# A change to a kernel

A Trainium2 kernel in raw Bass. Each change is traced through the code before it is run; then its result is given, and at the end why.

## The inputs

From the reference program:

~~~python
kernel_name = 'mk_adaln_d1_jaxref_r8_f7d8bc'
~~~

The reference program's inputs, by name, type and shape:

~~~text
L0_attn_x: float32 [16, 512, 128]
L0_attn_Win: float32 [128, 256]
L0_attn_bin_: float32 [256]
L0_attn_Bp: float32 [256, 16]
L0_attn_Cp: float32 [16, 256]
L0_attn_Dp: float32 [256]
L0_attn_Wout: float32 [256, 128]
L0_attn_bout: float32 [128]
L0_ffn_Wr: float32 [128, 8]
L0_ffn_br: float32 [8]
L0_ffn_W1: float32 [8, 128, 512]
L0_ffn_b1: float32 [8, 512]
L0_ffn_g1: float32 [8, 512]
L0_ffn_be1: float32 [8, 512]
L0_ffn_W2: float32 [8, 512, 128]
L0_ffn_b2: float32 [8, 128]
L0_ffn_g2: float32 [8, 128]
L0_ffn_be2: float32 [8, 128]
L0_c: float32 [16, 128]
L0_wmod: float32 [128, 768]
~~~

## The kernel

This version passes the check below. Parts that the changes do not touch are left out, as marked.

~~~python
from contextlib import ExitStack
import concourse.bass as bass
from concourse import mybir
def adaln_ssm_moe_kernel(nc, x_in, win_in, bin_in, bp_in, cp_in, dp_in, wout_in, bout_in, wr_in, br_in,
                         w1_in, b1_in, g1_in, be1_in, w2_in, b2_in, g2_in, be2_in, c_in, wmod_in, out):
    F32, F32R, BF16 = mybir.dt.float32, mybir.dt.float32r, mybir.dt.bfloat16
    I32, U32 = mybir.dt.int32, mybir.dt.uint32
    ALU = mybir.AluOpType
    ACT = mybir.ActivationFunctionType
    AX = mybir.AxisListType.X
    B, L, D = x_in.shape
    P = 128
    J = L // P
    T = B * L
    NT = T // P
    DI, NS = bp_in.shape
    CI = DI // P
    E, _, F = w1_in.shape
    CF = F // P
    TOPK = 2
    EPS = 1e-5
    DECAY = 0.9
    REGION = T + P
    EXPERT_TILES = TOPK * NT + E - 1
    SPARE = E * REGION
    NSPARE = EXPERT_TILES - TOPK * NT
# ... lines 27 to 30 left out
    ROUND1 = (ROUND1_BATCHES * J * TOPK * P - E * (P - 1)) // P
    ROUND2 = EXPERT_TILES - ROUND1
    assert ROUND1 % 8 == 0 and GROUP_ENDS[-1] == B and max(ROUND1, ROUND2) <= P
    assert D == P and B % 8 == 0 and E * CF == 4 * J * TOPK
    x_v = x_in.rearrange("b l d -> (b l) d").rearrange("(n p) d -> p n d", p=P)
    out_v = out.rearrange("b l d -> (b l) d").rearrange("(n p) d -> p n d", p=P)
    rows_d = nc.dram_tensor("expert_rows", (SPARE + NSPARE * P, ROW), F32, kind="Internal").ap()
# ... lines 38 to 43 stand in the diff
            return ctx.enter_context(nc.sbuf_tensor(name, shape, dt))
        def sem(name):
            return ctx.enter_context(nc.semaphore(name))
        bank = [ctx.enter_context(nc.psum_tensor(f"bank{n}", [P, 512], F32)) for n in range(8)]
        X = sb("X", [P, NT, D])
# ... lines 49 to 57 stand in the diff
        wz = sb("wz", [P, CI, D])
# ... lines 59 to 69 left out
        RESULTS = 4
        y = [sb(f"y_{q}", [P, D]) for q in range(RESULTS)]
# ... lines 72 to 83 left out
        be1r = sb("be1r", [E * CF, P])
# ... lines 85 to 91 stand in the diff
        b1lo = sb("b1lo", [E, F], F32R)
        b1_parts = sb("b1_parts", [P, E, F], F32R)
        onesr = sb("onesr", [P, P], F32R)
        onesf = sb("onesf", [P, P])
        offs = sb("offs", [P, P], I32)
        ident = sb("ident", [P, P])
        before = sb("before", [P, P], BF16)
# ... lines 99 to 103 left out
        iota_ei = sb("iota_ei", [P, E], I32)
        base_e = sb("base_e", [P, E])
        token_i = sb("token_i", [P, NT], I32)
# ... lines 107 to 135 left out
        slot = [sb(f"slot_{k}", [P, J, TOPK], I32) for k in range(RING)]
# ... lines 137 to 139 left out
        cnt_i = sb("cnt_i", [P, GROUPS, E], I32)
        nt_i = sb("nt_i", [P, EE], I32)
# ... lines 142 to 144 left out
        jump = sb("jump", [P, EE])
# ... lines 146 to 152 stand in the diff
        own_row = sb("own_row", [P, 1])
        past = sb("past", [P, EE])
        hop = sb("hop", [P, EE])
        full = sb("full", [P, E + EE])
# ... lines 157 to 167 stand in the diff
        r = h1T
        rT = h2T
        stf = [sb(f"stf_{q}", [P, 6]) for q in range(2)]
        mve = [sb(f"mve_{q}", [P, 2, 2]) for q in range(2)]
# ... lines 172 to 175 left out
        sty = [sb(f"sty_{q}", [P, 6]) for q in range(2)]
# ... lines 177 to 182 stand in the diff
        Y_SLOTS = 8
# ... lines 184 to 191 left out
        EARLY = GROUP_ENDS[-2]
        EARLY_TURN = EXPERT_TILES // 8 + 1 - EARLY
        def tiles_for(b):
            return GROUP_ENDS[[b < end for end in GROUP_ENDS].index(True)] * J * TOPK + E - 1
        assert all(tiles_for(b) + 8 <= (EARLY_TURN + b - 1) * 8 for b in range(EARLY))
# ... lines 197 to 199 left out
        x_loaded = [sem(f"x_loaded{n}") for n in range(XL)]
# ... lines 201 to 208 stand in the diff
        pool_consts = sem("pool_consts")
        dve_setup, act_setup, pe_setup = sem("dve_setup"), sem("act_setup"), sem("pe_setup")
        gb_stored, gb_loaded, b1_stored = sem("gb_stored"), sem("gb_loaded"), sem("b1_stored")
        (n1_ready, t1_done, h1T_ready, xi0_done, xi1_done, xi0_ready, xi1_ready, z_done, u_done, skip_ready,
         scan_ready, mix_ready, mix_done) = [sem(n) for n in (
             "n1_ready", "t1_done", "h1T_ready", "xi0_done", "xi1_done", "xi0_ready", "xi1_ready", "z_done",
             "u_done", "skip_ready", "scan_ready", "mix_ready", "mix_done")]
        (x1_ready, n2_ready, t2_done, h2T_ready, back_done, logit_done, rows_ready, logit_ready, best_ready,
         besti_ready, hot_ready, hots_ready, carry_ready, rank_done, place_ready, placed_ready, slot_ready,
         hotsum_ready, ids_ready) = [sem(n) for n in (
# ... lines 219 to 221 left out
        mv_ready, ve_ready, guess_ready, nm_ready = [sem(n) for n in ("mv_ready", "ve_ready", "guess_ready", "nm_ready")]
        newton = [[sem(f"{what}{n}_ready") for what in ("sq", "hv", "rs")] for n in range(3)]
        stats_ready, first_stats_ready = sem("stats_ready"), sem("first_stats_ready")
        rows_stored = [sem(f"rows_stored{k}") for k in range(RING)]
        sums_done, sums_copied, sums_stored, sums_loaded, w2_ready = (
            sem("sums_done"), sem("sums_copied"), sem("sums_stored"), sem("sums_loaded"), sem("w2_ready"))
        count_done, counts_ready, table_step, spread_ready, spread_done, table_ready, padding_stored = (
            sem("count_done"), sem("counts_ready"), sem("table_step"), sem("spread_ready"), sem("spread_done"),
            sem("table_ready"), sem("padding_stored"))
        hrow_loaded = [sem(f"hrow_loaded{n}") for n in range(SLOTS)]
        (t3_done, h3hi_ready, h3lo_ready, h_done, r_ready, tr_done, rT_ready, y_done, stf_ready, v0_ready, v_ready, sty_ready,
         vg_ready, vs_ready, y_ready, target_ready) = [sem(n) for n in (
             "t3_done", "h3hi_ready", "h3lo_ready", "h_done", "r_ready", "tr_done", "rT_ready", "y_done", "stf_ready", "v0_ready",
             "v_ready", "sty_ready", "vg_ready", "vs_ready", "y_ready", "target_ready")]
        mve_ready, sde_ready, rse_ready = sem("mve_ready"), sem("sde_ready"), sem("rse_ready")
        results_stored = [sem(f"results_stored{n}") for n in range(RESULTS)]
        gate_ready = sem("gate_ready")
        y01_loaded = [sem(f"y01_loaded{n}") for n in range(Y_SLOTS)]
        y0g_ready, ysum_ready, ygb_ready, osum_done, o_ready = (
            sem("y0g_ready"), sem("ysum_ready"), sem("ygb_ready"), sem("osum_done"), sem("o_ready"))
        out_stored = sem("out_stored")
        half_gate_ready, early_gates_ready = sem("half_gate_ready"), sem("early_gates_ready")
        early_loaded = [sem(f"early_loaded{q}") for q in range(2)]
        early_y0g_ready, early_sum_ready, early_gb_ready, early_out_ready = (
            sem("early_y0g_ready"), sem("early_sum_ready"), sem("early_gb_ready"), sem("early_out_ready"))
        block = ctx.enter_context(nc.Block())
        PER = 16 * J * TOPK
        def on(i, n):
# ... lines 250 to 256 stand in the diff
        def norms(s):
            return slice(0 if on(s - 1, EXPERT_TILES) else 1, 2 if on(s - 4, EXPERT_TILES) else 1)
# ... lines 259 to 286 stand in the diff
        def wide(ap):
            return ap.rearrange("p (o d) -> p o d", o=1)
        def tiles(b):
            return bass.ds(b * J, J)
        @block.sync
        def _(sp):
# ... lines 293 to 304 left out
            sp.dma_start(br[:], br_in.rearrange("(o e) -> o e", o=1).broadcast_to([P, E])).then_inc(small_loaded, 16)
            sp.dma_start(g1r[:], g1_in.rearrange("e (c p) -> (e c) p", p=P)).then_inc(gains_loaded, 16)
            sp.dma_start(be1r[:], be1_in.rearrange("e (c p) -> (e c) p", p=P)).then_inc(gains_loaded, 16)
# ... lines 308 to 315 stand in the diff
                sp.dma_start(w1_raw[n % 2], w1_in[n * W1E:(n + 1) * W1E].rearrange("e p f -> p e f")).then_inc(w1_loaded[n % 2], 16)
# ... lines 317 to 319 left out
            sp.dma_start(b2_rows[0:1, :, :], b2_in.rearrange("(o e) d -> o e d", o=1)).then_inc(b2_loaded, 16)
            for n in range(2, XL):
                sp.dma_start(X[:, n * NX:(n + 1) * NX, :], x_v[:, n * NX:(n + 1) * NX, :]).then_inc(x_loaded[n], 16)
            for n in range(2, E // W1E):
                load_w1(n)
            sp.wait_ge(dve_setup, SETUP_GB)
# ... lines 326 to 334 stand in the diff
            sp.dma_start(b1_parts[0:1, :, :].bitcast(F32), b1hi[:].bitcast(F32)).then_inc(b1_stored, 16)
            sp.dma_start(b1_parts[1:2, :, :].bitcast(F32), b1lo[:].bitcast(F32)).then_inc(b1_stored, 16)
# ... lines 337 to 360 stand in the diff
            sp.wait_ge(counts_ready, 1)
# ... lines 362 to 370 stand in the diff
            for k in range(RING):
                sp.wait_ge(rows_stored[k], stored(B + k, k))
            def results_of(tiles_stored):
                for n in range(RESULTS):
                    sp.wait_ge(results_stored[n], 16 * ((tiles_stored + RESULTS - 1 - n) // RESULTS))
# ... lines 376 to 380 left out
                sp.dma_start(early01[b % 2], results_v[:, tiles(b), :]).then_inc(early_loaded[b % 2], 16)
# ... lines 382 to 395 stand in the diff
            def load_results(b, n):
# ... lines 397 to 410 left out
        def _(pool):
# ... lines 412 to 416 left out
            nc.gpsimd.memset(b2_rows, 0.0).then_inc(pool_consts, 1)
            nc.gpsimd.memset(b1_parts[:].bitcast(F32), 0.0).then_inc(pool_consts, 1)
            pool.wait_ge(pool_consts, 7)
            for n in range(E // W1E):
# ... lines 421 to 424 left out
                for m in range(PIECES):
                    cut = slice(m * width, (m + 1) * width)
                    nc.gpsimd.tensor_copy(W1hi[:, part, cut], w1_raw[n % 2][:, :, cut]).then_inc(w1hi_ready, 1)
                for m in range(PIECES):
                    cut = slice(m * width, (m + 1) * width)
                    pool.wait_ge(w1hi_ready, n * PIECES + m + 1)
                    ins = nc.gpsimd.tensor_tensor(W1lo[:, part, cut], w1_raw[n % 2][:, :, cut], W1hi[:, part, cut], ALU.subtract)
# ... lines 432 to 437 left out
            def store_rows(q, n):
                nc.gpsimd.indirect_dma_start(
                    out=rows_d, out_offset=bass.IndirectOffsetOnAxis(ap=slot[q][:, n // TOPK, n % TOPK:n % TOPK + 1], axis=0),
# ... lines 441 to 445 left out
            with pool.Fori(0, B // RING - 1) as four:
                for k in range(RING):
                    store_batch(four * RING + k, k)
# ... lines 449 to 460 stand in the diff
                pool.wait_ge(y_ready, i + 1)
                pool.nop(nofuse=True)
                nc.gpsimd.indirect_dma_start(
# ... lines 464 to 471 stand in the diff
                    pool.wait_ge(gb_loaded, 16)
                if b >= 2:
                    pool.wait_ge(early_out_ready, b - 1)
                nc.gpsimd.tensor_tensor(early_gb[b % 2], ysum[b % 2][:], gb_rows[:, b:b + 1, :].broadcast_to([P, J, D]),
                                        ALU.mult).then_inc(early_gb_ready, 1)
            def early_out_of(b):
# ... lines 478 to 503 stand in the diff
        @block.scalar
        def _(act):
            act.wait_ge(mod_loaded, 32)
            nc.scalar.activation(c_act[:], c_sb[:], ACT.Silu).then_inc(act_setup, 1)
            def split_b1():
                act.wait_ge(gains_loaded, 48)
# ... lines 510 to 512 left out
            def normalise(b, dst, x_tiles, rs_, nm_, ready):
                for j in range(J):
                    ins = nc.scalar.activation(dst[:, j:j + 1, :], X[:, bass.ds(b * J + j, 1), :], ACT.Identity,
# ... lines 516 to 518 left out
            def mixer_step(s, q, e, k):
# ... lines 520 to 527 left out
                if on(s - 2, B):
                    act.wait_ge(t2_done, s - 1)
                    nc.scalar.activation(h2T[q][:], bank[6][:], ACT.Identity, bias=mod[:, 3, bass.ds(s - 2, 1)],
                                         scale=mod[:, 4, bass.ds(s - 2, 1)]).then_inc(h2T_ready, 1)
# ... lines 532 to 534 left out
                if on(s, B):
                    act.wait_ge(u_done, s + 1)
                    nc.scalar.activation(skip[q][:], bank[4][:], ACT.Identity, bias=ga_bout[:, bass.ds(s, 1)],
                                         scale=mod[:, 2, bass.ds(s, 1)]).then_inc(skip_ready, 1)
                if isinstance(s, int) and s == -1:
                    act.wait_ge(dve_setup, SETUP_GB)
                if on(s + 1, B):
                    act.wait_ge(t1_done, s + 2)
                    nc.scalar.activation(h1T[1 - q][:], bank[0][:], ACT.Identity, bias=mod[:, 0, bass.ds(s + 1, 1)],
                                         scale=mod[:, 1, bass.ds(s + 1, 1)]).then_inc(h1T_ready, 1)
# ... lines 545 to 557 left out
            def early_y0g(b, j):
                if b == 0 and j == 0:
                    act.wait_ge(early_gates_ready, 1)
                if j == 0:
                    act.wait_ge(early_loaded[b % 2], b // 2 * 16 + 16)
                    if b >= 2:
# ... lines 564 to 570 stand in the diff
                    nc.scalar.activation(h3hi[1 - q][:], bank[7 - q][:, 0:P], ACT.Copy).then_inc(h3hi_ready, 1)
                if on(s, EXPERT_TILES):
                    act.wait_ge(h_done, s + 1)
                    nc.scalar.activation(r[q][:], bank[1 + q][:], ACT.Relu).then_inc(r_ready, 1)
                if on(s - 3, EXPERT_TILES):
                    act.wait_ge(v0_ready, s - 2)
                    if on(s - 5, EXPERT_TILES):
                        act.wait_ge(vg_ready, s - 4)
                    nc.scalar.activation(v[1 - q][:], v0[1 - q], ACT.Relu).then_inc(v_ready, 1)
                if on(s - 1, EXPERT_TILES):
                    act.wait_ge(tr_done, s)
                    nc.scalar.activation(rT[1 - q][:], bank[3 * q][:], ACT.Copy).then_inc(rT_ready, 1)
                if on(s - 6, EXPERT_TILES):
                    act.wait_ge(vg_ready, s - 5)
                    act.wait_ge(rse_ready, s - 2)
                    if on(s - 6 - VS, EXPERT_TILES):
                        act.wait_ge(y_ready, s - 5 - VS)
                    nc.scalar.activation(vs[(n - 6) % VS], vg[q][:], ACT.Copy, scale=rse[q][:, 1:2]).then_inc(vs_ready, 1)
                if on(s - 1, EXPERT_TILES) or on(s - 4, EXPERT_TILES):
                    both = norms(s)
                    act.wait_ge(mve_ready, s)
                    nc.scalar.activation(sde[q][:, both], mve[q][:, both, 1], ACT.Sqrt, bias=eps[:]).then_inc(sde_ready, 1)
# ... lines 593 to 599 stand in the diff
            nc.scalar.activation(gate[:, 1, late], lead[:, late], ACT.Sigmoid, scale=-1.0).then_inc(gate_ready, 1)
# ... lines 601 to 622 left out
        def _(dve):
# ... lines 624 to 693 left out
            def round1_table():
# ... lines 695 to 698 left out
                link(vec.tensor_scalar(jump[:, 0:E], nt_f[:, 0:E], -float(P), float(REGION), ALU.mult, ALU.add))
                spread_table(E)
                link(vec.scalar_tensor_tensor(hop[:, 0:E], full[:, E:2 * E], float(ROUND1), ends[:, 0:E], ALU.add, ALU.subtract))
                link(vec.scalar_tensor_tensor(full[:, 0:E], hop[:, 0:E], 0.0, full[:, E:2 * E], ALU.max, ALU.min))
            def round2_table():
# ... lines 704 to 706 left out
                link(vec.tensor_scalar(cnt[:], cnt_i[:].rearrange("p g e -> p (g e)"), float(P - 1), None, ALU.add))
# ... lines 708 to 711 left out
                link(vec.scalar_tensor_tensor(
                    begin_row[:, 0:EE].rearrange("p (g e) -> p g e", e=E), full[:, 0:EE].rearrange("p (g e) -> p g e", e=E), float(P),
                    base_e[:].rearrange("p (o e) -> p o e", o=1).broadcast_to([P, GROUPS, E]), ALU.mult, ALU.add))
                link(vec.tensor_tensor(step_of[:], begin_row[:, 1:EE + 1], begin_row[:, 0:EE], ALU.subtract))
                link(vec.scalar_tensor_tensor(jump[:], nt_f[:], -float(P), step_of[:], ALU.mult, ALU.add))
                spread_table(EE)
# ... lines 718 to 726 stand in the diff
                both = slice(0 if on(s - 1, B) else J, 2 * J if on(s + 2, B) else J)
# ... lines 728 to 730 left out
                if on(a, B):
                    dve.wait_ge(z_done, s)
                    vec.tensor_tensor_scan(scan[p][:], decay[:], bank[3][:], 0.0, ALU.mult, ALU.add).then_inc(scan_ready, 1)
                if on(b, B):
                    dve.wait_ge(x_loaded[b * XL // B], 16)
                    for j in range(J):
                        ins = vec.bn_stats(st[q][:, J + j, :], X[:, bass.ds(b * J + j, 1), :])
                    ins.then_inc(first_stats_ready, 1)
                if on(c, B):
                    dve.wait_ge(logit_done, c + 1)
                    vec.tensor_tensor(logit[p][:], bank[7][:, 0:J * E].rearrange("p (j e) -> p j e", j=J),
                                      br[:].rearrange("p (o e) -> p o e", o=1).broadcast_to([P, J, E]),
                                      ALU.add).then_inc(logit_ready, 1)
                if on(a, B):
                    dve.wait_ge(skip_ready, s)
                    dve.wait_ge(scan_ready, s)
                    vec.scalar_tensor_tensor(mixT[p][:], scan[p][:], mod[:, 2, bass.ds(a, 1)], skip[p][:],
                                             ALU.mult, ALU.add).then_inc(mix_ready, 1)
# ... lines 749 to 767 left out
                if on(c, B):
# ... lines 769 to 778 left out
                    vec.tensor_tensor(hots[p][:], hot[p][:, :, 0, :], hot[p][:, :, 1, :], ALU.add).then_inc(hots_ready, 1)
                    vec.tensor_copy(rows[k3][:, :, D + 1], besti[p][:, :, 0]).then_inc(ids_ready, 1)
                if on(a, B):
                    xa = X[:, tiles(a), :]
                    dve.wait_ge(mix_done, s)
                    vec.tensor_tensor(xa, xa, bank[5][:].rearrange("p (j d) -> p j d", j=J), ALU.add).then_inc(x1_ready, 1)
# ... lines 785 to 810 left out
                if on(c, B):
                    dve.wait_ge(hots_ready, c + 1)
                    vec.tensor_reduce(hotsum[p][:], hots[p][:].rearrange("p j e -> p e j"), axis=AX,
                                      op=ALU.add).then_inc(hotsum_ready, 1)
                if any_norm:
                    dve.wait_ge(mv_ready, s + 3)
                    vec.tensor_scalar(ve[q][:, both], mv[q][:, both, 1], EPS, None, ALU.add).then_inc(ve_ready, 1)
                if any_norm:
# ... lines 819 to 823 left out
                    vec.tensor_scalar(rs[q][:, both].bitcast(I32), ve[q][:, both].bitcast(I32), -0.5, float(0x5F3759DF),
                                      ALU.mult, ALU.add).then_inc(guess_ready, 1)
# ... lines 826 to 828 left out
                if on(c, B):
# ... lines 830 to 834 left out
                    vec.tensor_tensor(place[p][:], bank[7][:, J * E:2 * J * E].rearrange("p (j e) -> p j e", j=J),
                                      base_e[:].rearrange("p (o e) -> p o e", o=1).broadcast_to([P, J, E]),
                                      ALU.add).then_inc(place_ready, 1)
                square(1)
                if on(c, B):
                    dve.wait_ge(hotsum_ready, c + 1)
                    vec.tensor_tensor(carry[:], carry[:], hotsum[p][:], ALU.add).then_inc(carry_ready, 1)
                times_v(1)
                if on(c, B):
                    dve.wait_ge(place_ready, c + 1)
                    vec.tensor_tensor(placed[p][:], hot[p][:],
                                      place[p][:].rearrange("p j (o e) -> p j o e", o=1).broadcast_to([P, J, TOPK, E]),
# ... lines 847 to 849 left out
                if on(c, B):
                    dve.wait_ge(placed_ready, c + 1)
                    with nc.allow_low_precision(reason="one whole number below 2**24 and zeros"):
                        vec.tensor_reduce(slot[k3][:], placed[p][:], axis=AX, op=ALU.add).then_inc(slot_ready, 1)
                times_v(2)
                refine(2)
                if any_norm:
                    dve.wait_ge(newton[2][2], s + 3)
                    vec.scalar_tensor_tensor(nm[q][:, both], mv[q][:, both, 0], -1.0, rs[q][:, both], ALU.mult,
# ... lines 859 to 865 stand in the diff
                                                       means[:, bass.ds(e - 2 + q, 1), :], ALU.mult, ALU.subtract)
                    ins.then_inc(w2_ready, 1)
                if isinstance(s, int) and s == 1:
                    dve.wait_ge(sums_done, 1)
                    dve.wait_ge(b2_loaded, 16)
                    for half in range(2):
                        part = slice(half * E // 2, (half + 1) * E // 2)
                        ins = vec.tensor_tensor(w2_sums[:, part, :], bank[6 + half][0:2, :].rearrange("k (e d) -> k e d", d=D),
                                                b2_rows[:, part, :], ALU.add)
# ... lines 875 to 884 left out
            mark(vec.tensor_reduce(ccol[:], cpT[:], axis=AX, op=ALU.add))
# ... lines 886 to 890 left out
            assert done[0] == SETUP_MIX
# ... lines 892 to 913 stand in the diff
                    if on(s - 7, EXPERT_TILES):
# ... lines 915 to 922 stand in the diff
                    vec.tensor_tensor(h3lo[p][:], bank[6 + p][:, 0:P], h3hi[p][:], ALU.subtract).then_inc(h3lo_ready, 1)
# ... lines 924 to 931 left out
                if on(s - 4, EXPERT_TILES):
                    dve.wait_ge(sty_ready, s - 3)
                    dve.nop(nofuse=True)
                    ins = vec.bn_aggr(mve[q][:, 1, :], sty[q][:])
                if on(s - 3, EXPERT_TILES):
                    target_of(s - 3, (n - 3) % SLOTS, not on(s - 3 - SLOTS, EXPERT_TILES))
                if on(s - 1, EXPERT_TILES):
                    dve.wait_ge(stf_ready, s)
                    dve.nop(nofuse=True)
                    ins = vec.bn_aggr(mve[q][:, 0, :], stf[p][:])
# ... lines 942 to 944 left out
                if b is not None and n % 2 == 1:
# ... lines 946 to 950 left out
                if isinstance(s, int) and s == 2:
                    dve.wait_ge(spread_done, 2)
                    write_table(bank[5], ROUND1, EXPERT_TILES)
                    dve.wait_ge(table_ready, 2)
            def early_gates():
                part = slice(0, EARLY * J)
                dve.wait_ge(half_gate_ready, 1)
                vec.tensor_scalar(gate[:, 1, part], gate[:, 0, part], -0.5, 0.5, ALU.mult, ALU.add)
                vec.tensor_scalar(gate[:, 0, part], gate[:, 0, part], 0.5, 0.5, ALU.mult, ALU.add).then_inc(early_gates_ready, 1)
            def early_sum(b, j):
# ... lines 961 to 963 left out
                ins = vec.scalar_tensor_tensor(ysum[b % 2][:, j, :], early01[b % 2][:, j, D:2 * D],
# ... lines 965 to 971 stand in the diff
            def sums(m):
                q, n, b = m % 2, m % Y_SLOTS, EARLY + m
                dve.wait_ge(y0g_ready, m + 1)
                for j in range(J):
                    ins = vec.scalar_tensor_tensor(ysum[q][:, j, :], y01[n][:, j, D:2 * D], gate[:, 1, b * J + j:b * J + j + 1],
                                                   y0g[q][:, j, :], ALU.mult, ALU.add)
# ... lines 978 to 981 left out
                vec.tensor_tensor(ygb[m % YGB][:], ysum[q][:], gb_rows[:, b:b + 1, :].broadcast_to([P, J, D]),
# ... lines 983 to 986 left out
        def _(pe):
# ... lines 988 to 999 left out
            def gains():
                pe.wait_ge(gains_loaded, 48)
                tr(bank[5][:, 0:E * CF], g1r[:], ident[0:E * CF, 0:E * CF])
                tr(bank[5][:, E * CF:2 * E * CF], be1r[:], ident[0:E * CF, 0:E * CF]).then_inc(pe_setup, 1)
            def sums_of(experts):
                pe.wait_ge(dve_setup, SETUP_SUMS)
                pe.wait_ge(w2_loaded, 16)
# ... lines 1007 to 1081 left out
            pe.wait_ge(w2_ready, B)
# ... lines 1083 to 1096 stand in the diff
                        pe.wait_ge(r_ready, s - 1)
                    mm(h, onesr[:], b1_parts[:, bass.ds(e, 1), :], start=True, stop=False)
# ... lines 1099 to 1111 stand in the diff
                        pe.wait_ge(v0_ready, s - 3)
                    for ch in range(CF):
                        ins = mm(acc, rT[q][:, ch * P:(ch + 1) * P], W2[:, bass.ds(e2 * CF + ch, 1), :],
                                 start=(ch == 0), stop=(ch == CF - 1))
                    ins.then_inc(y_done, 1)
                if isinstance(s, int) and s == 1:
                    pe.wait_ge(spread_ready, 2)
# ... lines 1119 to 1125 stand in the diff
                    pe.wait_ge(o_ready, m - YGB + 1)
# ... lines 1127 to 1137 left out
def kernel(**inputs):
# ... lines 1139 to 1143 left out
    for name in _INS:
        a = _np.ascontiguousarray(inputs[name])
        arrays[f"in_{name}"] = a
        args.append(nc.dram_tensor(f"in_{name}", a.shape, mybir.dt.from_np(a.dtype), kind="ExternalInput").ap())
    shape = tuple(inputs['L0_attn_x'].shape)
    args.append(nc.dram_tensor("out_x", shape, mybir.dt.float32, kind="ExternalOutput").ap())
# ... lines 1150 to 1152 left out
~~~

## The check

Each version is built for the chip and then run in the instruction-level simulator with its race detector on. The run must end, and the outputs must be finite and agree with the reference within bounds. A version can fail by a data race, a semaphore race, a deadlock, NaN or inf, wrong values, a read of memory that it has not written, or a refusal by the build. The simulator fills memory that was never written with NaN and refuses most reads of bytes that still belong to an earlier tile. The race detector takes semaphore waits and drains, with what follows from them, as order. Queue order serves between TensorE's matmuls and transposes, except in the row-tile case below; on another engine it does not order a compute instruction's write after an earlier compute instruction's read, whatever the distance. It also counts as data races, when nothing orders them, two engines on one PSUM bank and 32-partition quadrant, reads included; two matmuls from different row tiles of one tiling mode into one bank and quadrant; and two Pool instructions in which different Q7 cores both read or both write the same 16 partitions, the cores being counted from each operand's start partition. A wait on an engine's compute instruction covers its earlier compute instructions. Most reads of SBUF or PSUM bytes last written under another tensor's name are refused, padding included.

## Change 1, to the kernel above

~~~diff
--- before.py
+++ after.py
@@ -38,6 +38,7 @@
     results_d = nc.dram_tensor("expert_results", (TOPK * T, D), F32, kind="Internal").ap()
     results_v = results_d.rearrange("(n p k) d -> p n (k d)", p=P, k=TOPK)
     sums_d = nc.dram_tensor("column_sums", (2, E, D), F32, kind="Internal").ap()
+    shifts_d = nc.dram_tensor("expert_shifts", (E, 3 * D), F32, kind="Internal").ap()
     gates_d = nc.dram_tensor("gate_b_rows", (1, B * D), F32, kind="Internal").ap()
     with ExitStack() as ctx:
         def sb(name, shape, dt=F32):
@@ -49,9 +50,9 @@
         W1hi = sb("W1hi", [P, E, F], F32R)
         W1lo = sb("W1lo", [P, E, F], F32R)
         W2 = sb("W2", [P, E * CF, D])
-        c2 = sb("c2", [P, E, D])
-        g2 = sb("g2", [P, E, D])
-        be2 = sb("be2", [P, E, D])
+        SLOTS = 8
+        shifts = sb("shifts", [P, SLOTS, 3 * D])
+        shifts_flat = shifts[:].rearrange("p n d -> p (n d)")
         gb_rows = sb("gb_rows", [P, B, D])
         win = sb("win", [P, DI])
         wout = sb("wout", [P, CI, D])
@@ -85,7 +86,7 @@
         g1T = sb("g1T", [P, E * CF])
         be1_g1m = sb("be1_g1m", [P, E * CF, 2])
         means = gb_rows
-        b2_rows = c2[0:2, :, :]
+        b2_rows = shifts_flat[0:2, 2 * E * D:3 * E * D].rearrange("p (e d) -> p e d", e=E)
         w2_sums = means[0:2, 0:E, :]
         b1f = sb("b1f", [E, F])
         b1hi = sb("b1hi", [E, F], F32R)
@@ -146,7 +147,7 @@
         step_of = sb("step_of", [P, EE])
         begin_row = sb("begin_row", [P, EE + 1])
         W1E = 2
-        w1_raw = [t[:].rearrange("p e d -> p (e d)").rearrange("p (e f) -> p e f", e=W1E) for t in (g2, be2)]
+        w1_raw = [shifts_flat[:, q * W1E * F:(q + 1) * W1E * F].rearrange("p (e f) -> p e f", e=W1E) for q in range(2)]
         own_tile = sb("own_tile", [P, 1])
         own_e = sb("own_e", [P, 1])
         own_hop = sb("own_hop", [P, 1])
@@ -157,11 +158,8 @@
         own_turn = sb("own_turn", [P, 1])
         spread = sb("spread", [P, 2, P])
         tile_e = sb("tile_e", [P, EXPERT_TILES])
-        pe_experts = sb("pe_experts", [P, 4 + EXPERT_TILES], I32)
-        dve_experts = sb("dve_experts", [P, 4 + EXPERT_TILES], I32)
-        pool_experts = sb("pool_experts", [P, EXPERT_TILES], I32)
+        experts = sb("experts", [P, EXPERT_TILES], I32)
         tile_row = sb("tile_row", [P, EXPERT_TILES], I32)
-        SLOTS = 8
         hrow = [sb(f"hrow_{n}", [P, ROW])[:] for n in range(SLOTS)]
         h3hi = [sb(f"h3hi_{q}", [P, P], F32R) for q in range(2)]
         h3lo = [sb(f"h3lo_{q}", [P, P], F32R) for q in range(2)]
@@ -177,6 +175,7 @@
         vg = [sb(f"vg_{q}", [P, D]) for q in range(2)]
         VS = 8
         vs = [wmod[:, (2 + n) * D:(3 + n) * D] for n in range(4)] + [sb(f"vs_{n}", [P, D])[:] for n in range(4, VS)]
+        second_gains = [t[0:E, :] for t in vs[VS - 2:]]
         target = [sb(f"target_{n}", [P, 1], I32) for n in range(8)]
         gate = sb("gate", [P, TOPK, NT])
         COUNTS = slice(2 * J * E, 2 * J * E + E)
@@ -201,8 +200,9 @@
         small_loaded = sem("small_loaded")
         mod_loaded = sem("mod_loaded")
         w1_loaded = [sem(f"w1_loaded{q}") for q in range(2)]
-        w2_loaded, gains_loaded, rows_loaded = (
-            sem("w2_loaded"), sem("gains_loaded"), sem("rows_loaded"))
+        w2_loaded, gains_loaded, second_gains_loaded, shifts_stored = (
+            sem("w2_loaded"), sem("gains_loaded"), sem("second_gains_loaded"), sem("shifts_stored"))
+        shifts_loaded = [sem(f"shifts_loaded{n}") for n in range(SLOTS)]
         b2_loaded = sem("b2_loaded")
         w1hi_ready, w1lo_ready = sem("w1hi_ready"), sem("w1lo_ready")
         spare_stored = sem("spare_stored")
@@ -250,7 +250,7 @@
             return not isinstance(i, int) or 0 <= i < n
         FIRST1, LAST1 = -2, B + 2
         TURN = 8
-        FIRST2, LOOP2, LAST2 = -1, (2 * TURN, (EXPERT_TILES - 2) // TURN * TURN), EXPERT_TILES + 5
+        FIRST2, LAST2 = -1, EXPERT_TILES + 5
         assert B % RING == 0 and E == B // 2
         def stored(b, k):
             return (b - k) * (PER // RING)
@@ -259,28 +259,9 @@
         def run(step, first):
             for s in range(first, LAST1 + 1):
                 step(s, s % 2, s // 2, s % RING)
-        def run_tiles(engine, step, name=None, experts=None, oldest=0, loop_end=LOOP2[1]):
-            def load(start, count):
-                if experts is None:
-                    return None
-                _, values = nc.values_load_multi_w_load_instructions(
-                    experts[0:1, bass.ds(start + -oldest % 4, count)], engines=(name,), min_val=0, max_val=E - 1,
-                    skip_runtime_bounds_check_because="a count of experts, cut off at E - 1")
-                return values
-            def peeled(begin, end):
-                start = max(begin + oldest, 0)
-                loaded = load(start, min(end + oldest + 2, EXPERT_TILES) - start)
-                for s in range(begin, end):
-                    step(s, s % TURN, lambda k: loaded[s + k - start])
-            peeled(FIRST2, TURN)
-            peeled(TURN, LOOP2[0])
-            with engine.Fori(LOOP2[0] // TURN, loop_end // TURN) as turn:
-                loaded = load(turn * TURN + oldest, TURN + 2)
-                for n in range(TURN):
-                    step(turn * TURN + n, n, lambda k: loaded[k - oldest + n])
-            for begin in range(loop_end, LOOP2[1], TURN):
-                peeled(begin, begin + TURN)
-            peeled(LOOP2[1], LAST2 + 1)
+        def run_tiles(step):
+            for s in range(FIRST2, LAST2 + 1):
+                step(s, s % TURN)
         def early_batch(s):
             b = s // TURN - EARLY_TURN if isinstance(s, int) else -1
             return b if 0 <= b < EARLY else None
@@ -308,8 +289,6 @@
             sp.dma_start(b1f[:], b1_in).then_inc(gains_loaded, 16)
             sp.dma_start(X[:, NX:2 * NX, :], x_v[:, NX:2 * NX, :]).then_inc(x_loaded[1], 16)
             sp.dma_start(W2[:], w2_in.rearrange("e (c p) d -> p (e c) d", p=P)).then_inc(w2_loaded, 16)
-            def on_every_partition(src):
-                return src.rearrange("(o e) d -> o e d", o=1).broadcast_to([P, E, D])
             def load_w1(n):
                 if n >= 2:
                     sp.wait_ge(w1lo_ready, n - 1)
@@ -326,9 +305,10 @@
             sp.dma_start(gates_d.rearrange("o (b d) -> (o b) d", b=B), gb_raw[:]).then_inc(gb_stored, 16)
             sp.wait_ge(sums_copied, 1)
             sp.dma_start(sums_d, w2_sums).then_inc(sums_stored, 16)
+            sp.dma_start(shifts_d[:, 0:D].rearrange("(o e) d -> o e d", o=1), w2_sums[0:1, :, :]).then_inc(shifts_stored, 16)
             sp.wait_ge(sums_stored, 16)
-            for to, row in ((c2[:], 0), (means[:, 0:E, :], 1)):
-                sp.dma_start(to, sums_d[row:row + 1].broadcast_to([P, E, D])).then_inc(sums_loaded, 16)
+            sp.wait_ge(shifts_stored, 16)
+            sp.dma_start(means[:, 0:E, :], sums_d[1:2].broadcast_to([P, E, D])).then_inc(sums_loaded, 16)
             sp.wait_ge(dve_setup, SETUP_END)
             sp.wait_ge(act_setup, 2)
             sp.wait_ge(pool_consts, 7)
@@ -337,24 +317,35 @@
             sp.wait_ge(dve_setup, SETUP_PADDING)
             for n in range(NSPARE):
                 sp.dma_start(rows_d[SPARE + n * P:SPARE + (n + 1) * P, :], padding[:]).then_inc(spare_stored, 16)
+            for n, src in ((0, g2_in), (1, be2_in)):
+                sp.dma_start(second_gains[n], src).then_inc(second_gains_loaded, 16)
+            sp.wait_ge(second_gains_loaded, 32)
+            for n in range(2):
+                sp.dma_start(shifts_d[:, (1 + n) * D:(2 + n) * D], second_gains[n]).then_inc(shifts_stored, 16)
+            sp.wait_ge(shifts_stored, 48)
             sp.wait_ge(w1lo_ready, E // W1E)
-            sp.dma_start(g2[:], on_every_partition(g2_in)).then_inc(rows_loaded, 16)
-            sp.dma_start(be2[:], on_every_partition(be2_in)).then_inc(rows_loaded, 16)
             sp.wait_ge(table_ready, 1)
             starts = [sp.value_load(tile_row[0:1, n:n + 1], min_val=0, max_val=SPARE + (NSPARE - 1) * P) for n in range(SLOTS)]
             for k in range(RING):
                 sp.wait_ge(rows_stored[k], stored((ROUND1_BATCHES + RING - 1 - k) // RING * RING + k, k))
             def load_rows(i, n, start):
                 sp.dma_start(hrow[n], rows_d[bass.ds(start, P), :]).then_inc(hrow_loaded[n], 16)
-            def first_row(i):
-                return sp.value_load(tile_row[0:1, bass.ds(i, 1)], min_val=0, max_val=SPARE + (NSPARE - 1) * P)
-            def load_next(i, n):
-                start = first_row(i)
+            SHIFT_LAG = SLOTS // 2
+            def load_shifts(i):
+                e = sp.value_load(experts[0:1, i:i + 1], min_val=0, max_val=E - 1)
+                if i >= SLOTS:
+                    sp.wait_ge(y_ready, i + 1 - SLOTS)
+                sp.dma_start(shifts[:, i % SLOTS, :], shifts_d[bass.ds(e, 1), :].broadcast_to([P, 3 * D])).then_inc(shifts_loaded[i % SLOTS], 16)
+            def load_next(i):
+                start = sp.value_load(tile_row[0:1, i:i + 1], min_val=0, max_val=SPARE + (NSPARE - 1) * P)
                 sp.wait_ge(t3_done, i + 1 - SLOTS)
                 sp.wait_ge(target_ready, i + 1 - SLOTS)
-                load_rows(i, n, start)
+                load_rows(i, i % SLOTS, start)
+                load_shifts(i - SHIFT_LAG)
             for n in range(SLOTS):
                 load_rows(n, n, starts[n])
+            for n in range(SLOTS - SHIFT_LAG):
+                load_shifts(n)
             sp.wait_ge(gb_stored, 16)
             sp.wait_ge(w2_ready, B)
             sp.dma_start(gb_rows[:], gates_d.rearrange("o (b d) -> o b d", b=B).broadcast_to([P, B, D])).then_inc(gb_loaded, 16)
@@ -362,9 +353,8 @@
             for e in range(E):
                 n = sp.value_load(cnt_i[0:1, GROUPS - 1, e:e + 1], min_val=0, max_val=T)
                 sp.dma_start(rows_d[bass.ds(n + e * REGION, P), :], padding[:]).then_inc(padding_stored, 16)
-            with sp.Fori(1, ROUND1 // SLOTS) as turn:
-                for n in range(SLOTS):
-                    load_next(turn * SLOTS + n, n)
+            for i in range(SLOTS, ROUND1):
+                load_next(i)
             sp.wait_ge(table_ready, 2)
             sp.wait_ge(spare_stored, 16 * NSPARE)
             sp.wait_ge(padding_stored, 16 * E)
@@ -382,14 +372,16 @@
             def store_early(b):
                 sp.wait_ge(early_out_ready, b + 1)
                 sp.dma_start(out_v[:, tiles(b), :], X[:, tiles(b), :]).then_inc(out_stored, 16)
-            with sp.Fori(ROUND1 // SLOTS, EARLY_TURN) as turn:
-                for n in range(SLOTS):
-                    load_next(turn * SLOTS + n, n)
+            for i in range(ROUND1, EARLY_TURN * SLOTS):
+                load_next(i)
             for turn in range(EARLY_TURN, EARLY_TURN + EARLY + 2):
                 for i in range(turn * SLOTS, min((turn + 1) * SLOTS, EXPERT_TILES)):
-                    load_next(i, i % SLOTS)
+                    load_next(i)
                     if i % SLOTS == 1 and turn - EARLY_TURN < EARLY:
                         load_early(turn - EARLY_TURN)
+                if turn == EXPERT_TILES // SLOTS:
+                    for n in range(EXPERT_TILES - SHIFT_LAG, EXPERT_TILES):
+                        load_shifts(n)
                 if turn - EARLY_TURN >= 2:
                     store_early(turn - EARLY_TURN - 2)
             results_of(EXPERT_TILES)
@@ -449,12 +441,12 @@
             for b in range(B - RING, B - 1):
                 store_batch(b, b % RING)
             rows_of(B - 1)
-            def add_shift(i, n, first, expert):
+            def add_shift(i, n, first):
                 k = n % RESULTS
                 pool.wait_ge(vs_ready, i + 1)
                 if not first:
                     pool.wait_ge(results_stored[k], (i - k) * (16 // RESULTS))
-                nc.gpsimd.tensor_tensor(wide(y[k][:]), wide(vs[n % VS]), be2[:, bass.ds(expert, 1), :], ALU.add).then_inc(y_ready, 1)
+                nc.gpsimd.tensor_tensor(wide(y[k][:]), wide(vs[n % VS]), shifts[:, n:n + 1, 2 * D:3 * D], ALU.add).then_inc(y_ready, 1)
             def store_results(i, n):
                 k = n % RESULTS
                 pool.wait_ge(target_ready, i + 1)
@@ -464,8 +456,6 @@
                     out=results_d, out_offset=bass.IndirectOffsetOnAxis(ap=target[n % TURN][:], axis=0),
                     in_=y[k][:], in_offset=None, bounds_check=TOPK * T - 1, oob_is_err=False,
                 ).then_inc(results_stored[k], 16)
-            pool.wait_ge(rows_loaded, 32)
-            pool.wait_ge(table_ready, 1)
             def early_gb_of(b):
                 pool.wait_ge(early_sum_ready, b + 1)
                 if b == 0:
@@ -478,26 +468,20 @@
                 pool.wait_ge(early_gb_ready, b + 1)
                 nc.gpsimd.tensor_tensor(X[:, tiles(b), :], X[:, tiles(b), :], early_gb[b % 2], ALU.add).then_inc(early_out_ready, 1)
             def turn_of_results(turn, count, first):
-                _, expert = nc.values_load_multi_w_load_instructions(
-                    pool_experts[0:1, bass.ds(turn * TURN, count)], engines=(mybir.EngineType.Pool,), min_val=0,
-                    max_val=E - 1, skip_runtime_bounds_check_because="a count of experts, cut off at E - 1")
                 b = early_batch(turn * TURN)
                 for n in range(count):
                     if b is not None and n == 1:
                         early_gb_of(b)
                     if b is not None and n == 4:
                         early_out_of(b)
-                    add_shift(turn * TURN + n, n, first and n < RESULTS, expert[n])
+                    add_shift(turn * TURN + n, n, first and n < RESULTS)
                     if first:
                         store_rows((B - 1) % RING, n)
                     if n > 0 or not first:
                         store_results(turn * TURN + n - 1, (n - 1) % TURN)
             assert J * TOPK == TURN
             turn_of_results(0, TURN, True)
-            pool.wait_ge(table_ready, 2)
-            with pool.Fori(1, EARLY_TURN) as turn:
-                turn_of_results(turn, TURN, False)
-            for turn in range(EARLY_TURN, EXPERT_TILES // TURN):
+            for turn in range(1, EXPERT_TILES // TURN):
                 turn_of_results(turn, TURN, False)
             turn_of_results(EXPERT_TILES // TURN, EXPERT_TILES % TURN, False)
             store_results(EXPERT_TILES - 1, (EXPERT_TILES - 1) % TURN)
@@ -564,7 +548,7 @@
                         act.wait_ge(early_sum_ready, b - 1)
                 nc.scalar.activation(y0g[b % 2][:, j, :], early01[b % 2][:, j, 0:D], ACT.Copy,
                                      scale=gate[:, 0, b * J + j:b * J + j + 1]).then_inc(early_y0g_ready, 1)
-            def expert_step(s, n, _):
+            def expert_step(s, n):
                 q = n % 2
                 if on(s + 1, EXPERT_TILES):
                     act.wait_ge(t3_done, s + 2)
@@ -593,7 +577,7 @@
                 b = early_batch(s)
                 if b is not None and n % 2 == 0:
                     early_y0g(b, n // 2)
-            run_tiles(act, expert_step, loop_end=EARLY_TURN * TURN)
+            run_tiles(expert_step)
             act.wait_ge(ids_ready, B)
             late = slice(EARLY * J, NT)
             nc.scalar.activation(gate[:, 0, late], lead[:, late], ACT.Sigmoid)
@@ -718,9 +702,7 @@
             def write_table(of, begin, end):
                 tile_of, row_of = of[:, P:P + end - begin], of[:, 2 * P:2 * P + end - begin]
                 vec.tensor_copy(tile_e[:, begin:end], tile_of)
-                vec.tensor_scalar(pe_experts[:, 2 + begin:2 + end], tile_of, float(E - 1), None, ALU.min)
-                vec.tensor_scalar(pool_experts[:, begin:end], tile_of, float(E - 1), None, ALU.min)
-                vec.tensor_scalar(dve_experts[:, 1 + begin:1 + end], tile_of, float(E - 1), None, ALU.min)
+                vec.tensor_scalar(experts[:, begin:end], tile_of, float(E - 1), None, ALU.min)
                 vec.tensor_copy(tile_row[:, begin:end], row_of).then_inc(table_ready, 1)
             def mixer_step(s, q, e, k):
                 p = 1 - q
@@ -859,7 +841,7 @@
                                              ALU.mult).then_inc(nm_ready, 1)
                 if on(s - 3, B):
                     if isinstance(s, int) and s == 3:
-                        dve.wait_ge(sums_loaded, 32)
+                        dve.wait_ge(sums_loaded, 16)
                     for m in range(2):
                         n = (s - 3) * 2 + m
                         ins = vec.scalar_tensor_tensor(W2[:, bass.ds(n, 1), :], W2[:, bass.ds(n, 1), :], g1T[:, bass.ds(n, 1)],
@@ -892,22 +874,22 @@
             mixer_step(FIRST1 + 1, 1, (FIRST1 + 1) // 2, (FIRST1 + 1) % RING)
             gains_setup()
             run(mixer_step, FIRST1 + 2)
-            dve.wait_ge(rows_loaded, 32)
             dve.wait_ge(table_ready, 1)
             def target_of(i, n, first):
                 dve.wait_ge(hrow_loaded[n], (i + SLOTS - n) * (16 // SLOTS))
                 if not first:
                     dve.wait_ge(results_stored[n % RESULTS], (i - SLOTS - n % RESULTS) * (16 // RESULTS) + 16)
-                vec.scalar_tensor_tensor(target[n][:], hrow[n][:, D + 1:D + 2], tile_e[:, bass.ds(i, 1)],
+                vec.scalar_tensor_tensor(target[n][:], hrow[n][:, D + 1:D + 2], tile_e[:, i:i + 1],
                                          hrow[n][:, D:D + 1], ALU.not_equal, ALU.add).then_inc(target_ready, 1)
-            def expert_step(s, n, expert):
+            def expert_step(s, n):
                 q, p = n % 2, 1 - n % 2
                 if on(s - 3, EXPERT_TILES):
-                    e3 = expert(-3)
+                    n3 = (n - 3) % SLOTS
                     dve.wait_ge(y_done, s - 2)
+                    dve.wait_ge(shifts_loaded[n3], ((s - 3) // SLOTS + 1) * 16)
                     dve.wait_ge(rse_ready, s - 2)
                     vec.scalar_tensor_tensor(wide(v0[p]), wide(bank[4 + p][:, 0:D]), rse[q][:, 0:1],
-                                             c2[:, bass.ds(e3, 1), :], ALU.mult, ALU.add).then_inc(v0_ready, 1)
+                                             shifts[:, n3:n3 + 1, 0:D], ALU.mult, ALU.add).then_inc(v0_ready, 1)
                 if on(s - 2, EXPERT_TILES) or on(s - 5, EXPERT_TILES):
                     both = norms(s - 1)
                     dve.wait_ge(sde_ready, s - 1)
@@ -915,8 +897,8 @@
                         dve.wait_ge(vs_ready, s - 6)
                     vec.reciprocal(rse[p][:, both], sde[p][:, both]).then_inc(rse_ready, 1)
                 if on(s - 5, EXPERT_TILES):
-                    e = expert(-5)
-                    vec.scalar_tensor_tensor(wide(vg[p][:]), wide(v[p][:]), mve[p][:, 1, 0:1], g2[:, bass.ds(e, 1), :],
+                    n5 = (n - 5) % SLOTS
+                    vec.scalar_tensor_tensor(wide(vg[p][:]), wide(v[p][:]), mve[p][:, 1, 0:1], shifts[:, n5:n5 + 1, D:2 * D],
                                              ALU.subtract, ALU.mult).then_inc(vg_ready, 1)
                 if on(s + 1, EXPERT_TILES):
                     dve.wait_ge(h3hi_ready, s + 2)
@@ -965,7 +947,7 @@
                                                gate[:, 1, b * J + j:b * J + j + 1], y0g[b % 2][:, j, :], ALU.mult, ALU.add)
                 if j == J - 1:
                     ins.then_inc(early_sum_ready, 1)
-            run_tiles(dve, expert_step, mybir.EngineType.DVE, dve_experts, -5, EARLY_TURN * TURN)
+            run_tiles(expert_step)
             dve.wait_ge(gate_ready, 1)
             dve.wait_ge(gb_loaded, 16)
             dve.wait_ge(early_out_ready, EARLY)
@@ -1083,14 +1065,20 @@
             pe.wait_ge(w1lo_ready, E // W1E)
             pe.wait_ge(b1_stored, 32)
             pe.wait_ge(table_ready, 1)
-            def expert_step(s, n, expert):
+            expert_of = {}
+            def load_expert(i):
+                _, values = nc.values_load_multi_w_load_instructions(
+                    experts[0:1, i:i + 1], engines=(mybir.EngineType.PE,), min_val=0, max_val=E - 1,
+                    skip_runtime_bounds_check_because="a count of experts, cut off at E - 1")
+                expert_of[i] = values[0]
+            def expert_step(s, n):
                 q, p = n % 2, 1 - n % 2
                 if on(s + 1, EXPERT_TILES):
                     row_slot = (n + 1) % SLOTS
                     pe.wait_ge(hrow_loaded[row_slot], (s + 1 + SLOTS - row_slot) * (16 // SLOTS))
                     tr(bank[6 + p][:, 0:P], hrow[row_slot][:, 0:D], ident[:]).then_inc(t3_done, 1)
                 if on(s, EXPERT_TILES):
-                    e = expert(0)
+                    e = expert_of[s]
                     h = bank[1 + q][:].rearrange("p (o f) -> p o f", o=1)
                     pe.wait_ge(h3lo_ready, s + 1)
                     if on(s - 2, EXPERT_TILES):
@@ -1099,13 +1087,15 @@
                     mm(h, h3hi[q][:], W1hi[:, bass.ds(e, 1), :], start=False, stop=False)
                     mm(h, h3hi[q][:], W1lo[:, bass.ds(e, 1), :], start=False, stop=False)
                     mm(h, h3lo[q][:], W1hi[:, bass.ds(e, 1), :], start=False, stop=True).then_inc(h_done, 1)
+                if on(s + 1, EXPERT_TILES):
+                    load_expert(s + 1)
                 if on(s - 1, EXPERT_TILES):
                     pe.wait_ge(r_ready, s)
                     for ch in range(CF):
                         ins = tr(bank[3 * q][:, ch * P:(ch + 1) * P], r[p][:, ch * P:(ch + 1) * P], ident[:])
                     ins.then_inc(tr_done, 1)
                 if on(s - 2, EXPERT_TILES):
-                    e2 = expert(-2)
+                    e2 = expert_of[s - 2]
                     acc = bank[4 + q][:, 0:D].rearrange("p (o d) -> p o d", o=1)
                     pe.wait_ge(rT_ready, s - 1)
                     if on(s - 4, EXPERT_TILES):
@@ -1119,7 +1109,7 @@
                     mm(bank[5][:, P:3 * P], onesf[:], spread[:].rearrange("p t i -> p (t i)"), start=True, stop=True).then_inc(spread_done, 1)
                 if isinstance(s, int) and s == 2:
                     pe.wait_ge(table_ready, 2)
-            run_tiles(pe, expert_step, mybir.EngineType.PE, pe_experts, -2)
+            run_tiles(expert_step)
             def add_to_x(m):
                 acc = bank[m % YGB][:].rearrange("p (j d) -> p j d", j=J)
                 if m >= YGB:
~~~

### Trace

1. The diff in order:
 - New DRAM tensor `shifts_d` (E, 3*D).
 - `c2`, `g2`, `be2` become one ring, `shifts [P, SLOTS, 3*D]`, with the view `shifts_flat`.
 - `b2_rows` and `w1_raw` become views of `shifts_flat`.
 - Three expert tables become one, `experts`.
 - `second_gains` is laid over `vs_6` and `vs_7`, partitions 0:E.
 - Semaphores: `rows_loaded` goes; `second_gains_loaded`, `shifts_stored`, `shifts_loaded[8]` come.
 - `run_tiles` is fully unrolled.
 - SP: row 0 of the sums goes to `shifts_d`; gains are staged through `second_gains`; `load_shifts` is added with lag 4; loops are unrolled.
 - Pool: `add_shift` reads `shifts`; waits on `rows_loaded` and `table_ready` go.
 - ACT: only the driver changes.
 - DVE: one table write, `sums_loaded` 16, `shifts_loaded` waits, slots n3 and n5.
 - PE: `load_expert(s + 1)` in each step, kept in `expert_of`.

2. Sizes. `J * TOPK == TURN` = 8 gives J = 4. `E * CF == 4 * J * TOPK` gives 32. The view of `bank[6 + half]` holds half of E experts of D = 128 in 512 columns, so E = 8, CF = 4, F = 512, B = 16. Then T = 8192, NT = 64, EXPERT_TILES = 135, LAST2 = 140. `shifts` has 8*384 = 3072 floats. `w1_raw` takes 0:1024 and 1024:2048; `b2_rows` takes 2048:3072. They are disjoint and end exactly at the tensor's end. Space: 3*4096 B removed, 12288 B added, and the tables shrink.

3. Do the early ring loads overwrite live `w1_raw` or `b2_rows`? Slots 0 to 3 cover 0:1536, slots 4 to 7 the rest. SP first passes `sp.wait_ge(w1lo_ready, E // W1E)`, that is 4. Each `W1lo` piece waits for its `W1hi` copy, so both readers of all four chunks are earlier. `b2_rows` is read by the DVE before `sums_copied`, which SP waits for much earlier. All these views carry the name `shifts`, so no foreign name is read.

4. `shifts_d` column part 0. `w2_sums[0:1]` (in `gb_rows`) is stored with increment 16. SP waits `sums_stored` 16 and `shifts_stored` 16 before the DMA overwrites `means[:, 0:E, :]`. Only one DMA on `shifts_stored` is in flight there, so 16 is unambiguous. `sums_loaded` now gets one DMA, and the DVE waits 16. The DVE's `means` read follows that wait.

5. Parts 1 and 2. Both gains load with a wait for 32 in total, then both stores run, then the wait is 48 = 16 + 32. That is the full count of every DMA involved, as the Trainium skill's DMA page demands for landed data. The source is [8, 128] and the destination `shifts_d[:, (1 + n) * D:(2 + n) * D]` is [8, 128]. All of `shifts_d` is thus written before `load_shifts(0)`.

6. Does ACT write `vs_6` while the staging DMA still reads it? `vs` of tile 6 waits `vg_ready` 7, and the DVE reached that after `shifts_loaded[0]`. That DMA was issued after `shifts_stored` 48. The chain is complete.

7. Table reads. `experts[:, begin:end]` is written before `tile_row`, whose write raises `table_ready`; a wait on an engine's compute instruction covers its earlier compute instructions. SP waits 1 before the first loads. In `range(SLOTS, ROUND1)` it reads at most entry ROUND1 - 5. After that it waits for 2. PE waits 1, loads entry 0 at s = -1 and entries 1 to 3 by s = 2, and ROUND1 is a multiple of 8. At s = 2, `load_expert(3)` precedes the second wait but entry 3 is in round 1. Round 2 writes disjoint columns. Values are cut at 7, inside `shifts_d` and W1.

8. `expert_of`. Step s uses entry s, loaded at s - 1, and entry s - 2. At s = 134 the condition `on(135)` is false, so nothing past the table is read. At s = 136 entry 134 is used. All keys exist.

9. Slot arithmetic. v0 at s = 3 has n3 = 0 and waits 16; at s = 67, tile 64, n3 = 0, it waits (64//8 + 1)*16 = 144, the ninth load of slot 0; at s = 137, tile 134, n3 = 6, it waits 17*16 = 272, the 17th load (6, 14, ..., 134). vg at s = 5 uses n5 = 0; at s = 139, n = 3, n5 = 6, tile 134. Pool uses n = 134 % 8 = 6. All three agree on the slot. vg and Pool have no wait of their own: vg follows v0 on the DVE with its passed wait, and Pool waits `vs_ready`, which follows `vg_ready`.

10. Can a reload hit a slot still being read? `load_shifts(i)` waits `y_ready` i + 1 - 8, so Pool finished reading tile i - 8. That increment follows `vs_ready` and `vg_ready` of the same tile, and `vg_ready` covers the earlier v0 read. The previous load of the slot had fully landed too, so `shifts_loaded` never has two DMAs in flight on one semaphore.

11. Can SP now deadlock? `load_next(i)` needs `target_ready` i - 7, made in DVE step i - 5, whose v0 is tile i - 8. Shifts up to i - 5 have been issued by then. For i = 8: v0 of tile 0 needs slot 0, issued in the first four. `load_shifts(i - 4)` needs `y_ready` i - 11, tile i - 12, with ACT step i - 6. That step needs t3 of tile i - 5 and v0 of tile i - 9; rows to i and shifts to i - 5 are available. No cycle.

12. The early part. At turn t, `load_early` follows `load_next(8t+1)` and needs results up to tile 8t - 17, by the assert on `tiles_for`; shifts to 8t - 3 are issued. Pool pauses before `add_shift(8t+1)` until the DVE's step 8t+7, which needs shifts of tile 8t + 4. That load waits `y_ready` 8t - 3, already reached. `store_early` two turns later has shifts to 8t + 19. Turn 16 (`EXPERT_TILES // SLOTS`) loads 131 to 134 after `load_next(134)`; 134 waits `y_ready` 127, reachable with shifts to 130. It precedes `results_of(EXPERT_TILES)`.

13. Removed waits. Pool lost `rows_loaded` and both `table_ready` waits, but no longer reads a table, and its first tile work waits `vs_ready`. The DVE kept `table_ready` 1; its first `h3lo` waits a chain from `hrow_loaded`, which SP issues after all setup. Unrolled turns below EARLY_TURN give a negative b, hence None, as before.

14. Legality. DVE and Pool operands are [P, 1, 128], all starting at partition 0, in SBUF or one PSUM input. The broadcast DMA source is [P, 384] and the destination keeps 128 partitions outermost. The printed semaphores stay below the 256 on the core, of which some are reserved. PE and SP now make far more scalar register loads in straight-line code; each lives at most about three steps. Whether the builder reuses those registers is not shown, and the Trainium skill does not say; the older form already held several unrolled loads.

15. No fault follows from the printed lines. The riskiest access is the ring reload of `shifts` under three readers on two engines, closed by `sp.wait_ge(y_ready, i + 1 - SLOTS)`. The remaining doubt is register supply in the unrolled streams. The forecast is a pass.

Verdict before the run: it passes the check (chance of passing: 84 in 100).

### Result

The version passed the check. It also gave the right result on a Trainium2 chip.

## Why change 1 passed

A near version failed with a data race:

~~~text
RaceCondition: Single-core race (core 0)
WRITE(gb_rows) without proper synchronization with prior op READ(gb_rows) that updates shifts_stored to 16, but this WRITE only waited on shifts_stored >= 0. Both are SDMA packets (numbered per (queue, engine) ring, over the whole run, in the order their producers registered them): prior is packets on HWDGE queue of SP (qSPDynamicHW) engines 0,1,2,3,4,5,6,7 (#30 on engine 0); current is packets on HWDGE queue of SP (qSPDynamicHW) engines 0,1,2,3,4,5,6,7,8,9,10,11,12,13,14,15 (#31 on engine 0): the two DMAs spray these bytes over their engines differently (or the simulator does not know which e [cut]
[cut]
~~~

From that version to this one:

~~~diff
--- before.py
+++ after.py
@@ -308,4 +308,5 @@
             sp.dma_start(shifts_d[:, 0:D].rearrange("(o e) d -> o e d", o=1), w2_sums[0:1, :, :]).then_inc(shifts_stored, 16)
             sp.wait_ge(sums_stored, 16)
+            sp.wait_ge(shifts_stored, 16)
             sp.dma_start(means[:, 0:E, :], sums_d[1:2].broadcast_to([P, E, D])).then_inc(sums_loaded, 16)
             sp.wait_ge(dve_setup, SETUP_END)
@@ -842,5 +843,4 @@
                     if isinstance(s, int) and s == 3:
                         dve.wait_ge(sums_loaded, 16)
-                        dve.wait_ge(shifts_stored, 16)
                     for m in range(2):
                         n = (s - 3) * 2 + m
~~~

`w2_sums` is `means[0:2, 0:E, :]`, and `means` is `gb_rows`. SP issues two DMAs that read it: one into `sums_d`, and the new one of row 0 into `shifts_d`. The next DMA overwrites `means[:, 0:E, :]`, the same bytes. `sp.wait_ge(sums_stored, 16)` shows only that the first read has ended. `sp.wait_ge(shifts_stored, 16)`, before the overwrite is issued, closes the second; no other DMA on that semaphore is in flight then, so 16 is its full count.

The near version had that wait only on the DVE, before `W2` is scaled. That orders the DVE, not SP's overwrite. The message names exactly this pair: the READ of `gb_rows` that brings `shifts_stored` to 16, and a WRITE that waited for >= 0. SP's wait for 48 stands after the overwrite and cannot help. Both DMAs are on SP's queue, but the message shows them on 8 and 16 engines. The deciding rule is the Trainium skill's DMA page: nothing orders DMAs across the engines; the completion semaphore does.

Later reuse of `shifts` is held by `sp.wait_ge(y_ready, i + 1 - SLOTS)`: `y_ready` follows `vs_ready`, `vg_ready` and the v0 read of the same tile. Removing that line was not run.

The trace in hindsight. The forecast was right. Step 4 decided it: SP waits for both stores before the DMA overwrites `means[:, 0:E, :]`, which is the order the near version lacked. Steps 9 and 10 close the ring: tile 64 waits 144, tile 134 waits 272, and the reload waits for Pool's read. Step 7's "at most entry ROUND1 - 5" holds for `experts`, its subject; `tile_row` is read to ROUND1 - 1, also in round 1. Step 14 left register supply open and counted only printed semaphores; the build and the chip run settle both for this version. The closing step ranked the ring reload as riskiest, whereas the run near this one broke at the overwrite of `gb_rows`.

To carry over. When a change adds a second DMA that reads a buffer which a later DMA overwrites, check that the engine issuing the overwrite waits first for the full completion count of every such read. The same issuing queue orders the later write after the earlier read only within one DMA engine's ring, which is not enough where the two DMAs spread the bytes over their engines differently; nor does a wait on another engine order them unless the issuing engine then waits for something that follows that wait.
